# Expert phase, Pool engine: how the accumulating row scatters wait for their tile and for earlier scatters

A Trainium2 kernel in raw Bass, reviewed for correctness before it was run.

## The reference

~~~python
import numpy as np
import jax
import jax.numpy as jnp
def _softmax(x, axis=-1):
    return jax.nn.softmax(x, axis=axis)
def _gelu(x):
    return jax.nn.gelu(x, approximate=True)
def _silu(x):
    return jax.nn.silu(x)
def _sigmoid(x):
    return jax.nn.sigmoid(x)
def _layernorm(x, axis=-1, eps=1e-05):
    m = jnp.mean(x, axis=axis, keepdims=True)
    v = jnp.var(x, axis=axis, keepdims=True)
    return (x - m) / jnp.sqrt(v + eps)
def _scatter_add(tgt, idx, src, axis=0):
    return tgt.at[idx].add(src)
def _segment_sum(src, seg, n):
    return jax.ops.segment_sum(src, seg, n)
kernel_name = 'mk_early_fusion_d1_tok_img768_r4_62c36d'
def setup_inputs(seed: int=0):
    np.random.seed(seed)
    _w = jnp.asarray
    def _rec_inputs():
        import jax
        import jax.numpy as jnp
        _rk = jax.random.key(seed)
        x = -7.10856e-05 + 0.999911 * jax.random.normal(jax.random.fold_in(_rk, 1), (4, 32, 128, 128), jnp.float32)
        txt = -0.00271877 + 0.451779 * jax.random.normal(jax.random.fold_in(_rk, 2), (4, 128, 192), jnp.float32)
        return (x, txt)
    x, txt = _rec_inputs()
    def _L0_tok_setup():
        import jax, jax.numpy as jnp
        import numpy as np
        B, C, H, W = (8, 32, 128, 128)
        P = 8
        D = 128
        NH, DH = (8, 64)
        M = 512
        L = 2
        DOUT = 192
        INNER = NH * DH
        def _ln(x, g, b, eps=1e-05):
            mu = x.mean(-1, keepdims=True)
            xc = x - mu
            var = (xc * xc).mean(-1, keepdims=True)
            return xc * jax.lax.rsqrt(var + eps) * g + b
        def _forward(im, conv_w, conv_b, ln1_g, ln1_b, qkv_w, out_w, out_b, ln2_g, ln2_b, ff1_w, ff1_b, ff2_w, ff2_b, lnf_g, lnf_b, head_w, head_b):
            b, c, h, w = im.shape
            hp, wp = (h // P, w // P)
            patches = im.reshape(b, c, hp, P, wp, P)
            x = jnp.einsum('bchpwq,dcpq->bhwd', patches, conv_w)
            x = x.reshape(b, hp * wp, -1) + conv_b
            n = hp * wp
            scale = DH ** (-0.5)
            for i in range(ln1_g.shape[0]):
                y = _ln(x, ln1_g[i], ln1_b[i])
                qkv = y @ qkv_w[i]
                q, k, v = jnp.split(qkv, 3, axis=-1)
                to_heads = lambda t: t.reshape(b, n, NH, DH).transpose(0, 2, 1, 3)
                q, k, v = (to_heads(q), to_heads(k), to_heads(v))
                q = jax.nn.softmax(q, axis=-1) * scale
                k = jax.nn.softmax(k, axis=-2)
                ctx = jnp.einsum('bhnd,bhne->bhde', k, v)
                att = jnp.einsum('bhnd,bhde->bhne', q, ctx)
                att = att.transpose(0, 2, 1, 3).reshape(b, n, INNER)
                x = x + att @ out_w[i] + out_b[i]
                y = _ln(x, ln2_g[i], ln2_b[i])
                hdn = jax.nn.gelu(y @ ff1_w[i] + ff1_b[i], approximate=False)
                x = x + hdn @ ff2_w[i] + ff2_b[i]
            return _ln(x, lnf_g, lnf_b) @ head_w + head_b
        key = jax.random.key(seed)
        ks = iter(jax.random.split(key, 32))
        g = lambda shape, s=0.02: (jax.random.normal(next(ks), shape) * s).astype(jnp.float32)
        inp = {'im': jax.random.normal(next(ks), (B, C, H, W), dtype=jnp.float32), 'conv_w': g((D, C, P, P)), 'conv_b': jnp.zeros((D,), jnp.float32), 'ln1_g': jnp.ones((L, D), jnp.float32), 'ln1_b': jnp.zeros((L, D), jnp.float32), 'qkv_w': g((L, D, 3 * INNER)), 'out_w': g((L, INNER, D)), 'out_b': jnp.zeros((L, D), jnp.float32), 'ln2_g': jnp.ones((L, D), jnp.float32), 'ln2_b': jnp.zeros((L, D), jnp.float32), 'ff1_w': g((L, D, M)), 'ff1_b': jnp.zeros((L, M), jnp.float32), 'ff2_w': g((L, M, D)), 'ff2_b': jnp.zeros((L, D), jnp.float32), 'lnf_g': jnp.ones((D,), jnp.float32), 'lnf_b': jnp.zeros((D,), jnp.float32), 'head_w': g((D, DOUT)), 'head_b': jnp.zeros((DOUT,), jnp.float32)}
        return inp
    _L0_tok_all = _L0_tok_setup()
    _L0_tok_in = {k: v for k, v in _L0_tok_all.items() if k in ('conv_w', 'conv_b', 'ln1_g', 'ln1_b', 'qkv_w', 'out_w', 'out_b', 'ln2_g', 'ln2_b', 'ff1_w', 'ff1_b', 'ff2_w', 'ff2_b', 'lnf_g', 'lnf_b', 'head_w', 'head_b')}
    del _L0_tok_all
    def _L0_attn_setup():
        import jax, jax.numpy as jnp
        import numpy as np
        B, S, H, NH = (1, 512, 192, 12)
        HD = H // NH
        key = jax.random.key(seed)
        k0, k1, k2, k3 = jax.random.split(key, 4)
        BN = B * S
        return {'hidden_states': jax.random.normal(k0, (B, S, H), dtype=jnp.float32), 'g': jax.random.uniform(k1, (BN, BN), dtype=jnp.float32), 'attention_mask': jnp.zeros((B, S), dtype=jnp.float32), 'Wq': jax.random.normal(k2, (H, H), dtype=jnp.float32) * 0.02, 'bq': jnp.zeros((H,), dtype=jnp.float32), 'Wv': jax.random.normal(k3, (H, H), dtype=jnp.float32) * 0.02, 'bv': jnp.zeros((H,), dtype=jnp.float32)}
    _L0_attn_all = _L0_attn_setup()
    _L0_attn_in = {k: v for k, v in _L0_attn_all.items() if k in ('g', 'attention_mask', 'Wq', 'bq', 'Wv', 'bv')}
    del _L0_attn_all
    def _L0_ffn_setup():
        import jax, jax.numpy as jnp
        import numpy as np
        E = 16
        K = 4
        H = 192
        I = 384
        LIMIT = 7.0
        ALPHA = 1.702
        EPS = 1e-05
        def rmsnorm(x, scale):
            xf = x.astype(jnp.float32)
            inv = jax.lax.rsqrt(jnp.mean(xf * xf, axis=-1, keepdims=True) + EPS)
            return (xf * inv).astype(x.dtype) * scale
        def swiglu(x, limit=LIMIT, alpha=ALPHA):
            x_glu = x[..., ::2]
            x_lin = x[..., 1::2]
            x_glu = jnp.minimum(x_glu, limit)
            x_lin = jnp.clip(x_lin, -limit, limit)
            return x_glu * jax.nn.sigmoid(alpha * x_glu) * (x_lin + 1.0)
        key = jax.random.key(seed)
        ks = jax.random.split(key, 7)
        s = 0.02
        return {'x': jax.random.normal(ks[0], (2, 256, H), dtype=jnp.float32), 'norm_scale': jnp.ones((H,), dtype=jnp.float32), 'gate_w': jax.random.normal(ks[1], (E, H), dtype=jnp.float32) * s, 'gate_b': jnp.zeros((E,), dtype=jnp.float32), 'mlp1_w': jax.random.normal(ks[2], (E, 2 * I, H), dtype=jnp.float32) * s, 'mlp1_b': jax.random.normal(ks[3], (E, 2 * I), dtype=jnp.float32) * s, 'mlp2_w': jax.random.normal(ks[4], (E, H, I), dtype=jnp.float32) * s, 'mlp2_b': jax.random.normal(ks[5], (E, H), dtype=jnp.float32) * s}
    _L0_ffn_all = _L0_ffn_setup()
    _L0_ffn_in = {k: v for k, v in _L0_ffn_all.items() if k in ('norm_scale', 'gate_w', 'gate_b', 'mlp1_w', 'mlp1_b', 'mlp2_w', 'mlp2_b')}
    del _L0_ffn_all
    return {'x': x, 'txt': txt, 'L0_tok_conv_w': _L0_tok_in['conv_w'], 'L0_tok_conv_b': _L0_tok_in['conv_b'], 'L0_tok_ln1_g': _L0_tok_in['ln1_g'], 'L0_tok_ln1_b': _L0_tok_in['ln1_b'], 'L0_tok_qkv_w': _L0_tok_in['qkv_w'], 'L0_tok_out_w': _L0_tok_in['out_w'], 'L0_tok_out_b': _L0_tok_in['out_b'], 'L0_tok_ln2_g': _L0_tok_in['ln2_g'], 'L0_tok_ln2_b': _L0_tok_in['ln2_b'], 'L0_tok_ff1_w': _L0_tok_in['ff1_w'], 'L0_tok_ff1_b': _L0_tok_in['ff1_b'], 'L0_tok_ff2_w': _L0_tok_in['ff2_w'], 'L0_tok_ff2_b': _L0_tok_in['ff2_b'], 'L0_tok_lnf_g': _L0_tok_in['lnf_g'], 'L0_tok_lnf_b': _L0_tok_in['lnf_b'], 'L0_tok_head_w': _L0_tok_in['head_w'], 'L0_tok_head_b': _L0_tok_in['head_b'], 'L0_attn_g': _L0_attn_in['g'], 'L0_attn_attention_mask': _L0_attn_in['attention_mask'], 'L0_attn_Wq': _L0_attn_in['Wq'], 'L0_attn_bq': _L0_attn_in['bq'], 'L0_attn_Wv': _L0_attn_in['Wv'], 'L0_attn_bv': _L0_attn_in['bv'], 'L0_ffn_norm_scale': _L0_ffn_in['norm_scale'], 'L0_ffn_gate_w': _L0_ffn_in['gate_w'], 'L0_ffn_gate_b': _L0_ffn_in['gate_b'], 'L0_ffn_mlp1_w': _L0_ffn_in['mlp1_w'], 'L0_ffn_mlp1_b': _L0_ffn_in['mlp1_b'], 'L0_ffn_mlp2_w': _L0_ffn_in['mlp2_w'], 'L0_ffn_mlp2_b': _L0_ffn_in['mlp2_b']}
def reference(x, txt, L0_tok_conv_w, L0_tok_conv_b, L0_tok_ln1_g, L0_tok_ln1_b, L0_tok_qkv_w, L0_tok_out_w, L0_tok_out_b, L0_tok_ln2_g, L0_tok_ln2_b, L0_tok_ff1_w, L0_tok_ff1_b, L0_tok_ff2_w, L0_tok_ff2_b, L0_tok_lnf_g, L0_tok_lnf_b, L0_tok_head_w, L0_tok_head_b, L0_attn_g, L0_attn_attention_mask, L0_attn_Wq, L0_attn_bq, L0_attn_Wv, L0_attn_bv, L0_ffn_norm_scale, L0_ffn_gate_w, L0_ffn_gate_b, L0_ffn_mlp1_w, L0_ffn_mlp1_b, L0_ffn_mlp2_w, L0_ffn_mlp2_b):
    import jax
    import jax.numpy as jnp
    def _L0_tok_ref(im, conv_w, conv_b, ln1_g, ln1_b, qkv_w, out_w, out_b, ln2_g, ln2_b, ff1_w, ff1_b, ff2_w, ff2_b, lnf_g, lnf_b, head_w, head_b):
        import jax, jax.numpy as jnp
        import numpy as np
        B, C, H, W = (8, 32, 128, 128)
        P = 8
        D = 128
        NH, DH = (8, 64)
        M = 512
        L = 2
        DOUT = 192
        INNER = NH * DH
        def _ln(x, g, b, eps=1e-05):
            mu = x.mean(-1, keepdims=True)
            xc = x - mu
            var = (xc * xc).mean(-1, keepdims=True)
            return xc * jax.lax.rsqrt(var + eps) * g + b
        def _forward(im, conv_w, conv_b, ln1_g, ln1_b, qkv_w, out_w, out_b, ln2_g, ln2_b, ff1_w, ff1_b, ff2_w, ff2_b, lnf_g, lnf_b, head_w, head_b):
            b, c, h, w = im.shape
            hp, wp = (h // P, w // P)
            patches = im.reshape(b, c, hp, P, wp, P)
            x = jnp.einsum('bchpwq,dcpq->bhwd', patches, conv_w)
            x = x.reshape(b, hp * wp, -1) + conv_b
            n = hp * wp
            scale = DH ** (-0.5)
            for i in range(ln1_g.shape[0]):
                y = _ln(x, ln1_g[i], ln1_b[i])
                qkv = y @ qkv_w[i]
                q, k, v = jnp.split(qkv, 3, axis=-1)
                to_heads = lambda t: t.reshape(b, n, NH, DH).transpose(0, 2, 1, 3)
                q, k, v = (to_heads(q), to_heads(k), to_heads(v))
                q = jax.nn.softmax(q, axis=-1) * scale
                k = jax.nn.softmax(k, axis=-2)
                ctx = jnp.einsum('bhnd,bhne->bhde', k, v)
                att = jnp.einsum('bhnd,bhde->bhne', q, ctx)
                att = att.transpose(0, 2, 1, 3).reshape(b, n, INNER)
                x = x + att @ out_w[i] + out_b[i]
                y = _ln(x, ln2_g[i], ln2_b[i])
                hdn = jax.nn.gelu(y @ ff1_w[i] + ff1_b[i], approximate=False)
                x = x + hdn @ ff2_w[i] + ff2_b[i]
            return _ln(x, lnf_g, lnf_b) @ head_w + head_b
        return _forward(im, conv_w, conv_b, ln1_g, ln1_b, qkv_w, out_w, out_b, ln2_g, ln2_b, ff1_w, ff1_b, ff2_w, ff2_b, lnf_g, lnf_b, head_w, head_b)
    def _L0_attn_ref(hidden_states, g, attention_mask, Wq, bq, Wv, bv):
        import jax, jax.numpy as jnp
        import numpy as np
        B, S, H, NH = (1, 512, 192, 12)
        HD = H // NH
        hs = jnp.swapaxes(hidden_states, 0, 1)
        s, b, h = hs.shape
        BN = s * b
        q = hs @ Wq.T + bq
        v = hs @ Wv.T + bv
        q = jnp.swapaxes(q.reshape(s, b, NH, HD), 0, 1).reshape(NH, BN, HD)
        q = q / jnp.maximum(jnp.linalg.norm(q, axis=2, keepdims=True), 1e-12)
        v = jnp.swapaxes(v.reshape(s, b, NH, HD), 0, 1).reshape(BN, NH, HD)
        bool_mask = (attention_mask >= 0).reshape(-1, 1).astype(g.dtype)
        _g_masked = g * (bool_mask @ bool_mask.T)
        AB = jnp.einsum('hnd,hmd->hnm', q, q)
        AA = jnp.sum(q * q, axis=-1, keepdims=True)
        sim = -(AA - 2.0 * AB + jnp.swapaxes(AA, -1, -2)) * HD ** (-0.5)
        attn = jax.nn.softmax(sim, axis=-1)
        out = jnp.einsum('hnm,hmd->hnd', attn, jnp.swapaxes(v, 0, 1))
        out = out.reshape(b, s, NH, HD).reshape(b, s, h)
        return out
    def _L0_ffn_ref(x, norm_scale, gate_w, gate_b, mlp1_w, mlp1_b, mlp2_w, mlp2_b):
        import jax, jax.numpy as jnp
        import numpy as np
        E = 16
        K = 4
        H = 192
        I = 384
        LIMIT = 7.0
        ALPHA = 1.702
        EPS = 1e-05
        def rmsnorm(x, scale):
            xf = x.astype(jnp.float32)
            inv = jax.lax.rsqrt(jnp.mean(xf * xf, axis=-1, keepdims=True) + EPS)
            return (xf * inv).astype(x.dtype) * scale
        def swiglu(x, limit=LIMIT, alpha=ALPHA):
            x_glu = x[..., ::2]
            x_lin = x[..., 1::2]
            x_glu = jnp.minimum(x_glu, limit)
            x_lin = jnp.clip(x_lin, -limit, limit)
            return x_glu * jax.nn.sigmoid(alpha * x_glu) * (x_lin + 1.0)
        B, T, _ = x.shape
        t = rmsnorm(x, norm_scale)
        g = jnp.einsum('bth,eh->bte', t, gate_w) + gate_b
        top_vals, top_idx = jax.lax.top_k(g, K)
        route_w = jax.nn.softmax(top_vals, axis=-1)
        t_flat = t.reshape(B * T, H)
        idx_flat = top_idx.reshape(B * T, K)
        w_flat = route_w.reshape(B * T, K)
        onehot = jax.nn.one_hot(idx_flat, E, dtype=t_flat.dtype)
        comb = jnp.einsum('nke,nk->ne', onehot, w_flat)
        h = jnp.einsum('nh,ech->nec', t_flat, mlp1_w) + mlp1_b
        a = swiglu(h)
        y = jnp.einsum('nec,ehc->neh', a, mlp2_w) + mlp2_b
        out_flat = jnp.einsum('neh,ne->nh', y, comb)
        return x + out_flat.reshape(B, T, H)
    h = _L0_tok_ref(x, L0_tok_conv_w, L0_tok_conv_b, L0_tok_ln1_g, L0_tok_ln1_b, L0_tok_qkv_w, L0_tok_out_w, L0_tok_out_b, L0_tok_ln2_g, L0_tok_ln2_b, L0_tok_ff1_w, L0_tok_ff1_b, L0_tok_ff2_w, L0_tok_ff2_b, L0_tok_lnf_g, L0_tok_lnf_b, L0_tok_head_w, L0_tok_head_b)
    h = jnp.concatenate([h, txt], axis=1)
    h = h + _L0_attn_ref(_layernorm(h, axis=-1), L0_attn_g, L0_attn_attention_mask, L0_attn_Wq, L0_attn_bq, L0_attn_Wv, L0_attn_bv)
    h = h + _L0_ffn_ref(_layernorm(h, axis=-1), L0_ffn_norm_scale, L0_ffn_gate_w, L0_ffn_gate_b, L0_ffn_mlp1_w, L0_ffn_mlp1_b, L0_ffn_mlp2_w, L0_ffn_mlp2_b)
    return h
_drawn_inputs = setup_inputs
def setup_inputs(seed=0):
    import zlib
    import numpy as np
    out = dict(_drawn_inputs(seed))
    spreads = {'L0_tok_conv_b': (0.0, 0.1),
     'L0_tok_ln1_g': (1.0, 0.6),
     'L0_tok_ln1_b': (0.0, 0.8),
     'L0_tok_out_b': (0.0, 0.1),
     'L0_tok_ln2_g': (1.0, 0.6),
     'L0_tok_ln2_b': (0.0, 0.8),
     'L0_tok_ff1_b': (0.0, 0.328),
     'L0_tok_ff2_b': (0.0, 0.1),
     'L0_tok_lnf_g': (1.0, 0.2),
     'L0_tok_lnf_b': (0.0, 0.1),
     'L0_tok_head_b': (0.0, 0.1),
     'L0_attn_bq': (0.0, 2.0),
     'L0_attn_bv': (0.0, 0.1),
     'L0_ffn_norm_scale': (1.0, 0.6),
     'L0_ffn_gate_b': (0.0, 0.547)}
    factors = {'L0_tok_qkv_w': 8.0,
     'L0_tok_out_w': 8.0,
     'L0_attn_Wq': 64.0,
     'L0_ffn_gate_w': 2.715,
     'L0_ffn_mlp1_b': 24.711,
     'L0_ffn_mlp2_b': 7.488}
    for name, (base, spread) in spreads.items():
        noise = np.random.default_rng([zlib.crc32(name.encode()), seed]).standard_normal(out[name].shape)
        drawn = base * np.exp(spread * noise) if base else spread * noise
        out[name] = jnp.asarray(drawn.astype(out[name].dtype))
    for name, factor in factors.items():
        out[name] = (out[name] * factor).astype(out[name].dtype)
    return out
~~~

## The kernel before

This version passed the check below.

Parts that the change does not touch are left out, as marked.

~~~python
import concourse.bass as bass
from concourse import mybir
from contextlib import ExitStack
import math
P = 128
NB, NPIX, D, KT = 4, 256, 128, 16
NT_IMG = NB * NPIX // P
LAYERS, INNER, HD, MLP = 2, 512, 64, 512
NPAIR = INNER // P
C, NH, DH = 192, 12, 16
NT = 12
KEYB = 12
QS = 1536
CB = C - P
QG = 4
QW = QS // QG
STK = 52
STKW = 64
ROW2 = 64
E, TOPK, FF = 16, 4, 384
BUCKET = QS + P
BIAS_BANK = (3, 4, 5, 0, 1, 2)
SPARE = E * BUCKET
MT = (TOPK * QS - E) // P + E
NSPARE = MT - TOPK * NT
COMB = C + CB
TOKEN = COMB + E
RW = TOKEN + 1
NW = 4
W1C = 2 * FF + FF
HROW = P // 2
DUMP = NT * P
LANE = [("conv", 0)]
for _l in range(LAYERS):
    LANE += [(_s, _l) for _s in ("T", "A", "Q", "B", "K", "W", "C", "T", "D1", "D2")]
LANE += [("T", LAYERS), ("H", 0), ("PT", 0), ("PP", 0)]
FIRST_LANE = LANE + [("S0", 0), ("S1", 0), ("S2", 0)]
TEXT_LANE = [("N", 0), ("PT", 0), ("PP", 0)]
CLOSE = [("PT", 0, 0), ("PP", 0, None), ("D2", 1, 3), ("H", 0, 1), ("T", LAYERS, 2), ("PP", 0, 0), ("T", LAYERS, 3),
         ("PT", 0, 1), ("H", 0, 2), ("H", 0, 3), ("S0", 0, 0), ("PP", 0, 1), ("PT", 0, 2), ("PT", 0, 3),
         ("S1", 0, 0), ("S2", 0, 0), ("PP", 0, 2), ("PP", 0, 3)]
def schedule():
    lanes = [(len(LANE) - 5 + i, TEXT_LANE, None, (6 * i + 2, 6 * i + 5)) for i in range(2)]
    lanes += [(b, LANE if b else FIRST_LANE, b, (3 * b, 3 * b + 1)) for b in range(NB)]
    order = [(*lane[slot - start], b, tiles) for slot in range(len(LANE) + NB - 1)
             for start, lane, b, tiles in lanes if 0 <= slot - start < len(lane)]
    order[1:3] = [order[2], order[1]]
    names = [job[:3] for job in order]
    begin = names.index(("PP", 0, None), names.index(("PP", 0, None)) + 1)
    named = dict(zip(names[begin:], order[begin:]))
    order[begin:] = [named[name] for name in CLOSE]
    return order
NORMS = ("conv", "C", "D2", "H", "N")
ACC_JOBS = {"conv": 2, "A": 2, "K": 1, "C": 2, "D2": 2, "H": 2}
ACT_JOBS = {"T": 1, "A": 2, "D1": 2, "PT": 1, "PP": 2}
TOK_ACC, TOK_ACT = [sum(_jobs.get(_s, 0) for _s, *_ in schedule()) for _jobs in (ACC_JOBS, ACT_JOBS)]
def fusion_kernel(nc, patches, conv_w, cols, rows, qkv_w, out_w, ff1_w, ff2_w, head_w, txt,
                  wqv_a, wqv_b, gate_a, gate_b, nscale, w1_a, w1_b, w2, b2, out, xs):
    f32, f16, i32, u32 = mybir.dt.float32, mybir.dt.float16, mybir.dt.int32, mybir.dt.uint32
    ALU, ACT, AX = mybir.AluOpType, mybir.ActivationFunctionType, mybir.AxisListType
    ctx = ExitStack()
    with ctx:
        def sb(name, shape, dt=f32):
            return ctx.enter_context(nc.sbuf_tensor(name, shape, dt))
        def sem(name):
            return ctx.enter_context(nc.semaphore(name))
        ps = ctx.enter_context(nc.psum_tensor("ps", [P, 8 * 512], f32))
        def bank(i):
            return ps[:, i * 512:(i + 1) * 512]
        big = sb("big", [P, E * 2 * 768 + E * 3 * C])
        at = [0]
        def carve(n):
            at[0] += n
            return big[:, at[0] - n:at[0]]
        patch_sb = [carve(KT * NPIX).rearrange("p (k n) -> p k n", k=KT) for _ in range(NB)]
        convw_sb = carve(KT * D).rearrange("p (k d) -> p k d", k=KT)
        qkvw_sb = carve(LAYERS * 3 * INNER).rearrange("p (l n) -> p l n", l=LAYERS)
        outw_sb = carve(LAYERS * NPAIR * D).rearrange("p (l k d) -> p l k d", l=LAYERS, k=NPAIR)
        ff1w_sb = carve(LAYERS * MLP).rearrange("p (l n) -> p l n", l=LAYERS)
        ff2w_sb = carve(LAYERS * 4 * D).rearrange("p (l k d) -> p l k d", l=LAYERS, k=4)
        hnT_more = big[:, at[0]:at[0] + 2 * NPIX]
        k_tok = carve(NT_IMG * INNER).rearrange("p (t n) -> p t n", t=NT_IMG)
        mlp_hid = carve(4 * NT_IMG * P).rearrange("p (h n) -> p h n", h=4)
        yT = carve(NT_IMG * P)
        image_sb = [big[:, b * KT * NPIX:(b + 1) * KT * NPIX].rearrange("p (i n) -> p i n", i=4) for b in range(NB)]
        q_tok, v_tok = [[image_sb[t // 2][:, i, (t % 2) * INNER:(t % 2 + 1) * INNER] for t in range(NT_IMG)]
                        for i in range(2)]
        kT, qT = [[image_sb[b][:, i, :].rearrange("p (h n) -> p h n", h=NPAIR) for b in range(NB)] for i in (2, 3)]
        at[0] = 0
        v_perm = carve(NT * C).rearrange("p (t c) -> p t c", t=NT)
        w2_sb = carve(E * 3 * C)
        w1_tile = [carve(W1C) for _ in range(NW)]
        w1_t = [t[:, 0:768] for t in w1_tile]
        w1_h = [t[:, 768:W1C] for t in w1_tile]
        at[0] = NB * KT * NPIX
        stk = carve(NH * STKW + 8 * STKW).bitcast(f16)
        xt = [carve(RW) for _ in range(NW)]
        b1_rows = carve(P)[0:E * 6]
        b1_cols = carve(E * 6)
        t_row = [carve(RW) for _ in range(2)]
        probs4 = carve(QS)
        mid = sb("mid", [P, 8448 + NH * STKW])
        probs = [mid[:, i * QS:(i + 1) * QS] for i in range(3)] + [probs4]
        ab = mid[:, 3 * QS:5 * QS].bitcast(f16)
        keysT, qrysT = [[ab[:, (2 * i + k) * QS:(2 * i + k + 1) * QS] for i in range(2)] for k in range(2)]
        vhead = [mid[:, 5 * QS + i * KEYB * 32:5 * QS + (i + 1) * KEYB * 32]
                 .rearrange("p (k d) -> p k d", k=KEYB) for i in range(2)]
        key_flat, qry_flat = stk[:, 0:NH * P], stk[:, NH * P:(NH + 8) * P]
        key_both = key_flat.rearrange("p (h i c) -> p h i c", h=NH, i=2)
        key_tok = key_both[:, :, 0, :]
        qry_tok = qry_flat[:, 0:6 * P].rearrange("p (h c) -> p h c", h=NH)
        qry_more = qry_flat[:, 6 * P:8 * P].rearrange("p (j c) -> p j c", j=2)
        qry_late = qry_flat[:, 0:2 * P].rearrange("p (j c) -> p j c", j=2)[:, :, STKW:STKW + STK]
        x_res = mid[:, 0:1024].rearrange("p (t d) -> p t d", t=NT_IMG)
        x_nrm = mid[:, 1024:2048].rearrange("p (t d) -> p t d", t=NT_IMG)
        ctx_bd = mid[:, 2048:4096].rearrange("p (b k d) -> p b k d", b=NB, k=NPAIR)
        ctx_w = mid[:, 4096:6144].rearrange("p (b k d) -> p b k d", b=NB, k=NPAIR)
        wqva_sb = mid[:, 6144:6528]
        wqvb_sb = mid[0:CB + 1, 6528:6912]
        hnT_both = [t.rearrange("p (s n) -> p s n", s=2) for t in (mid[:, 6912:7424], hnT_more)]
        hnT = [[both[:, s, :] for s in range(2)] for both in hnT_both]
        h_nrm = [[mid[:, base + 192 * i:base + 192 + 192 * i] for i in range(2)] for base in (7424, 8752)]
        rows_sb = mid[:, 7808:7808 + 5 * D]
        done_e, done_t = [mid[:, E * i:E * (i + 1)] for i in range(2)]
        over = mid[:, 128:128 + E * NT].rearrange("p (e t) -> p e t", e=E)
        ej, sj, rowj, tmpj = [mid[:, 64 + i:65 + i] for i in range(4)]
        plan_cols = mid[:, 72:74]
        combT = mid[0:E, 2560:2560 + NT * P]
        b2_sb = mid[0:E, 8560:8560 + C]
        edges = mid[:, 8512:8512 + NT]
        w_all = mid[:, 6720:6720 + MT]
        tok_all = mid[:, 6784:6784 + MT]
        tok_idx = [mid[:, 6848 + i:6849 + i].bitcast(u32) for i in range(NW)]
        xtT = [mid[:, 384 + i * 256:640 + i * 256] for i in range(2)]
        glu = [mid[:, 896 + i * FF:1280 + i * FF] for i in range(2)]
        lin = [mid[:, 1664 + i * FF:2048 + i * FF] for i in range(2)]
        sig = [mid[:, 2432 + i * FF:2816 + i * FF] for i in range(2)]
        prod = [mid[:, 3200 + i * FF:3584 + i * FF] for i in range(2)]
        actv = [mid[:, 3968 + i * FF:4352 + i * FF] for i in range(2)]
        yt = [mid[:, 5504 + i * C:5696 + i * C] for i in range(NW)]
        v_dram = nc.dram_tensor("v_dram", (QS, C), f32, kind="Internal").ap()
        w1_cat = nc.dram_tensor("w1_cat", (E * P, W1C), f32, kind="Internal").ap()
        odd_sum = nc.dram_tensor("odd_sum", (DUMP + P, C), f32, kind="Internal").ap()
        sums = (out, odd_sum)
        h_res = sb("h_res", [P, NT, C])
        qv = sb("qv", [P, NT, 2 * C])
        cols_sb = sb("cols_sb", [P, 18])
        ident = sb("ident", [P, P])
        ones = sb("ones", [P, P])
        tri = sb("tri", [P, P], f16)
        ones16 = sb("ones16", [P, P], f16)
        zero_rows = sb("zero_rows", [P, RW])
        gatea_sb = sb("gatea_sb", [P, E])
        gateb_sb = sb("gateb_sb", [CB + 1, E])
        nscale_sb = sb("nscale_sb", [P, C])
        iota_e = sb("iota_e", [P, E])
        token_no = sb("token_no", [P, NT])
        bucket0 = sb("bucket0", [P, E])
        euler = sb("euler", [P, TOPK])
        phalf = sb("phalf", [P, NT])
        nhalf = sb("nhalf", [P, NT])
        stat, mv = [[sb(f"{name}{i}", [P, 2, n]) for i in range(2)] for name, n in (("stat", 6), ("mv", 2))]
        vps, rstd = [[sb(f"{name}{i}", [P, 2]) for i in range(2)] for name in ("vps", "rstd")]
        sq = sb("sq", [P, C])
        qn = sb("qn", [P, C])
        cnt, tiles_e, ends = [qn[:, 16 * i:16 * i + 16] for i in range(3)]
        ss = sb("ss", [P, NH])
        nrm = sb("nrm", [P, NH])
        nrmc = sb("nrmc", [P, NH])
        rn = sb("rn", [P, NH])
        aa = sb("aa", [P, NH])
        o_acc = sb("o_acc", [P, QW])
        knmax, ksum, krec, krec8 = [o_acc[:, 16 * i:16 * i + 16].rearrange("p (h b) -> p h b", h=NPAIR) for i in range(4)]
        qmax, qsum, qrec = [o_acc[:, 64 * i:64 * i + 64].rearrange("p (t h) -> p t h", t=NT_IMG) for i in range(1, 4)]
        o_rec = sb("o_rec", [P, 3, QG])
        o_nrm = sb("o_nrm", [P, C])
        headw_sb = o_nrm[:]
        ej_i, row_i, exrow_i = [o_nrm[0:1, MT * i:MT * (i + 1)].bitcast(i32) for i in range(3)]
        ln = sb("ln", [P, C])
        headb_sb = ln[:]
        ms = sb("ms", [P, 1])
        mse = sb("mse", [P, 1])
        rms = sb("rms", [P, 1])
        slot_u = [sb(f"slot_u{i}", [P, TOPK], u32) for i in range(2)]
        bank_mark = sb("bank_mark", [P, 1])
        tT = sb("tT", [P, 2 * P])
        logit = sb("logit", [P, E])
        top_i = sb("top_i", [P, 8], u32)
        top_f = sb("top_f", [P, TOPK])
        onehot = sb("onehot", [P, TOPK, E])
        mask = sb("mask", [P, E], f16)
        seen = sb("seen", [P, E], f16)
        slot_e = sb("slot_e", [P, E])
        slot_oh = sb("slot_oh", [P, TOPK, E])
        comb_all = sb("comb_all", [P, NT, E])
        gd = sb("gd", [P, TOPK])
        slot_f = gd
        wexp = sb("wexp", [P, TOPK])
        wsum = sb("wsum", [P, 1])
        wrec = sb("wrec", [P, 1])
        top8 = sb("top8", [P, 8])
        convw_in, patch0_in, patch1_in = [[sem(f"{name}{q}") for q in range(4)] for name in ("convw_in", "patch0_in", "patch1_in")]
        patch_in = [None, None] + [sem(f"patch_in{b}") for b in range(2, NB)]
        rows_in, tokw_in = sem("rows_in"), sem("tokw_in")
        small_in, cols_in, qkvw_in, headb_in = sem("small_in"), sem("cols_in"), sem("qkvw_in"), sem("headb_in")
        xbias_ready = sem("xbias_ready")
        consts_ready = sem("consts_ready")
        pool_step = sem("pool_step")
        dve_step = sem("dve_step")
        acc_ready, acc_taken = sem("acc_ready"), sem("acc_taken")
        act_ready, act_taken = sem("act_ready"), sem("act_taken")
        kt_ready, kt_taken = sem("kt_ready"), sem("kt_taken")
        kmax_ready = sem("kmax_ready")
        trq_ready, trq_taken = sem("trq_ready"), sem("trq_taken")
        trk_ready, trk_taken = sem("trk_ready"), sem("trk_taken")
        ctxw_ready, ctxw_taken = sem("ctxw_ready"), sem("ctxw_taken")
        mv_ready, rstd_ready = sem("mv_ready"), sem("rstd_ready")
        y_ready = sem("y_ready")
        qexp_ready, qrec_ready, qnorm_ready = sem("qexp_ready"), sem("qrec_ready"), sem("qnorm_ready")
        w_in = sem("w_in")
        scores_ready, probs_ready, probs_used = sem("scores_ready"), sem("probs_ready"), sem("probs_used")
        stack_ready, stack_in, tr_ready, tr_taken = sem("stack_ready"), sem("stack_in"), sem("tr_ready"), sem("tr_taken")
        vhead_ready = sem("vhead_ready")
        v_out, v_in = sem("v_out"), sem("v_in")
        ss_ready, nrm_ready = sem("ss_ready"), sem("nrm_ready")
        oacc_ready = sem("oacc_ready")
        onrm_ready, h_ready = sem("onrm_ready"), sem("h_ready")
        lmv_ready, lrstd_ready = sem("lmv_ready"), sem("lrstd_ready")
        ms_ready, rms_ready = sem("ms_ready"), sem("rms_ready")
        t_ready, mask_ready, slots_ready = sem("t_ready"), sem("mask_ready"), sem("slots_ready")
        rows_out = [sem("rows_out0"), sem("rows_out1")]
        base_ready = sem("base_ready")
        plan_cols_ready, plan_ready = sem("plan_cols_ready"), sem("plan_ready")
        spare_zero, buckets_zero = sem("spare_zero"), sem("buckets_zero")
        x_in, x_read = [sem(f"x_in{q}") for q in range(NW)], sem("x_read")
        b2_in, x_copied = sem("b2_in"), sem("x_copied")
        b1_in = sem("b1_in")
        w1_in, w1_joined = [sem(f"w1_in{q}") for q in range(NW)], sem("w1_joined")
        xT_ready = sem("xT_ready")
        h_done, glu_ready, lin_ready, sig_ready = sem("h_done"), sem("glu_ready"), sem("lin_ready"), sem("sig_ready")
        prod_ready, actv_ready = sem("prod_ready"), sem("actv_ready")
        y_psum, y_sb = sem("y_psum"), sem("y_sb")
        y_ready2, y_out = sem("y_ready2"), [sem("y_out0"), sem("y_out1")]
        zero_sums, sums_joined = sem("zero_sums"), sem("sums_joined")
        gd_ready, wexp_ready, token_ready = sem("gd_ready"), sem("wexp_ready"), sem("token_ready")
        combT_psum, combT_ready = sem("combT_psum"), sem("combT_ready")
        bias_psum, bias_added = sem("bias_psum"), sem("bias_added")
        out_init, plan_consts = sem("out_init"), sem("plan_consts")
        NCONST = 17
        def head_base(n):
            return 4 * n - 6 if not isinstance(n, int) or n >= 2 else 1
        def held_wait(eng, s, value):
            if not isinstance(value, int):
                value = eng.snap(value)
                eng.wait_ge(consts_ready, NCONST)
            eng.wait_ge(s, value)
        class Chain:
            def __init__(self, eng, s):
                self.eng, self.sem, self.base, self.n = eng, s, 0, 0
            def __call__(self, ins, held=False):
                self.n += 1
                ins.then_inc(self.sem, 1)
                (held_wait if held else type(self.eng).wait_ge)(self.eng, self.sem, self.base + self.n)
            def rebase(self, base):
                self.base, self.n = base, 0
        DVE_STEPS = 23
        POOL_STEPS = 2
# ... lines 268 to 371 left out
        def _(pool):
            step = Chain(pool, pool_step)
            nc.gpsimd.memset(ident[:], 0.0).then_inc(consts_ready, 1)
            nc.gpsimd.memset(ones[:], 1.0).then_inc(consts_ready, 1)
            nc.gpsimd.memset(ones16[:], 1.0).then_inc(consts_ready, 1)
            pool.wait_ge(consts_ready, 3)
# ... lines 378 to 404 left out
                nc.gpsimd.tensor_tensor(r[:, 0:n], v[:, 0:n], nhalf[:, 0:n], ALU.pow).then_inc(rstd_ready, 1)
            def norm_root(n):
                pool.wait_ge(ss_ready, n + 1)
                nc.gpsimd.tensor_tensor(nrm[:], ss[:], phalf[:, 0:NH], ALU.pow).then_inc(nrm_ready, 1)
            norms, qs, jobs = 0, 0, 0
            for stage, l, b, tiles in schedule():
                jobs += ACC_JOBS.get(stage, 0)
                if stage == "K":
                    ctx_jobs = jobs
                if stage == "PT" and tiles[0] == 2:
                    pool.wait_ge(acc_taken, ctx_jobs)
                    nc.gpsimd.memset(key_both[:, :, :, 50:52], -0.5).then_inc(consts_ready, 1)
                    nc.gpsimd.memset(key_both[:, :, :, STK:STKW], 0.0).then_inc(consts_ready, 1)
                    nc.gpsimd.memset(qry_tok[:, :, STK:STKW], 0.0).then_inc(consts_ready, 1)
                    nc.gpsimd.memset(qry_more[:, :, STK:P], 0.0).then_inc(consts_ready, 1)
                    nc.gpsimd.memset(qry_tok[:, :, 48:50], -0.5).then_inc(consts_ready, 1)
                    for i, t in enumerate(hnT[1]):
                        pool.wait_ge(consts_ready, NCONST + 5 + i)
                        nc.gpsimd.memset(t[CB:CB + 1, P:2 * P], 1.0).then_inc(consts_ready, 1)
                    pool.wait_ge(consts_ready, NCONST + 7)
                if stage == "S0":
                    norm_root(0)
                if stage == "S1":
                    norm_root(1)
                if stage == "T" and l < LAYERS:
                    pool.wait_ge(y_ready, t_norm[b])
                    off = D * (1 + l) if before_attention[b] else D * (3 + l)
                    before_attention[b] = not before_attention[b]
                    x = x_res[:, 2 * b:2 * b + 2, :]
                    nc.gpsimd.tensor_tensor(x, x, rows_sb[:, off:off + D].unsqueeze(1).broadcast_to([P, 2, D]),
                                            ALU.add).then_inc(xbias_ready, 1)
                if stage == "Q":
                    for t in (2 * b, 2 * b + 1):
                        qs += 1
                        pool.wait_ge(qrec_ready, qs)
                        v = q_tok[t].rearrange("p (h d) -> p h d", h=8)
                        nc.gpsimd.tensor_tensor(v, v, qrec[:, t, :].unsqueeze(2).broadcast_to([P, 8, HD]),
                                                ALU.mult).then_inc(qnorm_ready, 1)
                if stage in NORMS:
                    ln_rstd(norms, 2)
                    norms += 1
                    t_norm[b] = norms
            pool.wait_ge(acc_taken, TOK_ACC)
            pool.wait_ge(act_taken, TOK_ACT)
            for r in range(2):
                step(nc.gpsimd.memset(vhead[r][:, :, 16:32], 0.0))
                step(nc.gpsimd.memset(vhead[r][:, :, 16:17], 1.0))
            def head_v(n, r):
                nc.gpsimd.tensor_copy(vhead[r][:, :, 0:DH], v_perm[:, :, bass.ds(n * DH, DH)]).then_inc(vhead_ready, 1)
            def route(r):
                pool.wait_ge(onrm_ready, r + 1)
                hr = h_res[:, bass.ds(r, 1), :].rearrange("p a c -> p (a c)")
                nc.gpsimd.tensor_tensor(hr, hr, o_nrm[:], ALU.add).then_inc(h_ready, 1)
            def route2(r):
                held_wait(pool, lmv_ready, r + 1)
                step(nc.gpsimd.tensor_scalar(vps[0][:, 0:1], mv[0][:, 0, 1:2], 1e-5, None, ALU.add))
                nc.gpsimd.tensor_tensor(rstd[0][:, 0:1], vps[0][:, 0:1], nhalf[:, 0:1], ALU.pow).then_inc(lrstd_ready, 1)
                held_wait(pool, ms_ready, r + 1)
                step(nc.gpsimd.tensor_scalar(mse[:], ms[:], 1.0 / C, 1e-5, ALU.mult, ALU.add))
                nc.gpsimd.tensor_tensor(rms[:], mse[:], nhalf[:, 0:1], ALU.pow).then_inc(rms_ready, 1)
            def base_add(r):
                hr = h_res[:, bass.ds(r, 1), :].rearrange("p a c -> p (a c)")
                nc.gpsimd.tensor_tensor(hr, hr, ln[:], ALU.add).then_inc(base_ready, 1)
            def weights(r):
                held_wait(pool, gd_ready, r + 1)
                nc.gpsimd.tensor_tensor(wexp[:], euler[:], gd[:], ALU.pow).then_inc(wexp_ready, 1)
            def scatter(r, par):
                held_wait(pool, slots_ready, r + 1)
                for k in range(TOPK):
                    nc.gpsimd.indirect_dma_start(
                        xs[:, :], bass.IndirectOffsetOnAxis(ap=slot_u[par][:, k:k + 1], axis=0),
                        t_row[par][:], None).then_inc(rows_out[par], 16)
            def pool_head(n, par, old=True, prep2=True):
                pool.wait_ge(oacc_ready, n)
                head_v(n + 1, 1 - par)
                if old:
                    weights(n - 2)
                if prep2:
                    norm_root(n + 2)
                route(n - 1)
                route2(n - 1)
                base_add(n - 1)
                if old:
                    scatter(n - 2, par)
            pool.wait_ge(v_in, 16 * NB)
            head_v(0, 0)
            pool.wait_ge(buckets_zero, 16 * E)
            head_v(1, 1)
            norm_root(2)
            pool_head(1, 1, old=False)
            before = step.n
            with pool.Fori(0, 4) as i:
                for p in (0, 1):
                    step.rebase(i * (2 * POOL_STEPS) + (before + POOL_STEPS * p))
                    pool_head(i * 2 + (2 + p), p)
                    assert step.n == POOL_STEPS, step.n
            step.rebase(before + 8 * POOL_STEPS)
            pool_head(NT - 2, 0, prep2=False)
            nc.gpsimd.iota(edges, pattern=[[P, NT]], base=0, channel_multiplier=0,
                           allow_small_or_imprecise_dtypes=True).then_inc(plan_consts, 1)
            route(NT - 2)
            weights(NT - 3)
            route2(NT - 2)
            base_add(NT - 2)
            scatter(NT - 3, 1)
            weights(NT - 2)
            route(NT - 1)
            route2(NT - 1)
            scatter(NT - 2, 0)
            weights(NT - 1)
            base_add(NT - 1)
            scatter(NT - 1, 1)
            def add_rows(j, q, before):
                r = q % 2
                if before is not None:
                    held_wait(pool, y_out[r], before)
                held_wait(pool, y_ready2, j + 1)
                nc.gpsimd.indirect_dma_start(
                    sums[r], bass.IndirectOffsetOnAxis(ap=tok_idx[q], axis=0), yt[q], None,
                    compute_op=ALU.add).then_inc(y_out[r], 16)
            pool.wait_ge(out_init, 16)
            add_rows(0, 0, None)
            pool.wait_ge(zero_sums, 16)
            add_rows(1, 1, None)
            add_rows(2, 2, 16)
            add_rows(3, 3, 16)
            with pool.Fori(1, MT // NW) as i:
                for q in range(NW):
                    add_rows(i * NW + q, q, i * 32 + q // 2 * 16)
            for j in range(MT // NW * NW, MT):
                add_rows(j, j % NW, j // 2 * 16)
            pool.wait_ge(y_out[0], 16 * (MT // 2 + 1))
            pool.wait_ge(y_out[1], 16 * (MT // 2))
            pool.dma_start(out[0:DUMP, :].rearrange("(a b) c -> a (b c)", b=6),
                           odd_sum[0:DUMP, :].rearrange("(a b) c -> a (b c)", b=6),
                           max_dma_last_dim=4608, accum_op=ALU.add).then_inc(sums_joined, 16)
        @block.tensor
        def _(pe):
            acc, acts, kts = [0], [0], [0]
            def acc_job():
                if acc[0] >= 2:
                    pe.wait_ge(acc_taken, acc[0] - 1)
                acc[0] += 1
                return bank((acc[0] - 1) % 2)
            def act_job():
                if acts[0] >= 2:
                    pe.wait_ge(act_taken, acts[0] - 1)
                acts[0] += 1
                return bank(2 + (acts[0] - 1) % 2)
            b7 = bank(7)
            pe.wait_ge(consts_ready, NCONST)
            trks, trqs, ctxws = 0, 0, 0
            norms, qs, pts = 0, 0, 0
            norm_of, t_job, kt_of, v_job, trk_of, trq_of, ctx_job, ctxw_of, hid_job, pt_of, half_of = ({} for _ in range(11))
            for stage, l, b, tiles in schedule():
                mine = (2 * b, 2 * b + 1) if b is not None else ()
                if stage == "conv" and b < 2:
                    tile = [acc_job()[:, 0:D] for s in range(2)]
                    for k in range(KT):
                        if k * 4 % KT == 0:
                            pe.wait_ge(convw_in[k * 4 // KT], 16)
                            pe.wait_ge((patch0_in, patch1_in)[b][k * 4 // KT], 16)
                        for s in range(2):
                            last = nc.tensor.matmul(tile[s], patch_sb[b][:, k, s * P:s * P + P], convw_sb[:, k, :],
                                                    start=(k == 0), stop=(k == KT - 1))
                            if k == KT - 1:
                                last.then_inc(acc_ready, 1)
                if stage == "conv" and b >= 2:
                    pe.wait_ge(patch_in[b], 16)
                    for s in range(2):
                        o = acc_job()[:, 0:D]
                        for k in range(KT):
                            last = nc.tensor.matmul(o, patch_sb[b][:, k, s * P:s * P + P], convw_sb[:, k, :],
                                                    start=(k == 0), stop=(k == KT - 1))
                        last.then_inc(acc_ready, 1)
                if stage == "T":
                    pe.wait_ge(y_ready, norm_of[b])
                    o = act_job()
                    for s in range(2):
                        last = nc.tensor.transpose(o[:, s * P:(s + 1) * P], x_nrm[:, 2 * b + s, :], ident[:])
                    last.then_inc(act_ready, 1)
                    t_job[b] = acts[0]
                if stage == "A":
                    if b == 0 and l == 0:
                        pe.wait_ge(qkvw_in, 16)
                    pe.wait_ge(act_taken, t_job[b])
                    for hp in range(2):
                        if kts[0] >= 2:
                            pe.wait_ge(kt_taken, kts[0] - 1)
                        o = bank(4 + kts[0] % 2)
                        kts[0] += 1
                        for s in range(2):
                            h = 2 * hp + s
                            last = nc.tensor.matmul(o[:, s * NPIX:(s + 1) * NPIX],
                                                    qkvw_sb[:, l, INNER + h * P:INNER + (h + 1) * P],
                                                    yT[:, b * NPIX:(b + 1) * NPIX], start=True, stop=True)
                        last.then_inc(kt_ready, 1)
                    kt_of[b] = kts[0]
                    for t in mine:
                        o = act_job()
                        nc.tensor.matmul(o, yT[:, t * P:(t + 1) * P], qkvw_sb[:, l, 2 * INNER:3 * INNER],
                                         start=True, stop=True).then_inc(act_ready, 1)
                        o = acc_job()
                        nc.tensor.matmul(o, yT[:, t * P:(t + 1) * P], qkvw_sb[:, l, 0:INNER],
                                         start=True, stop=True).then_inc(acc_ready, 1)
                    v_job[b] = acts[0]
                if stage == "B":
                    pe.wait_ge(kt_taken, kt_of[b])
                    for t in mine:
                        if trks:
                            pe.wait_ge(trk_taken, trks)
                        if ctxws:
                            pe.wait_ge(ctxw_taken, ctxws)
                        for h in range(NPAIR):
                            last = nc.tensor.transpose(bank(7)[:, h * P:(h + 1) * P], kT[b][:, h, (t % 2) * P:(t % 2 + 1) * P],
                                                       ident[:])
                        last.then_inc(trk_ready, 1)
                        trks += 1
                        qs += 1
                        pe.wait_ge(qnorm_ready, qs)
                        if trqs:
                            pe.wait_ge(trq_taken, trqs)
                        for h in range(NPAIR):
                            last = nc.tensor.transpose(bank(6)[:, h * P:(h + 1) * P], q_tok[t][:, h * P:(h + 1) * P], ident[:])
                        last.then_inc(trq_ready, 1)
                        trqs += 1
                    trq_of[b] = trqs
                    trk_of[b] = trks
                if stage == "W":
                    pe.wait_ge(tokw_in, 16 * 4)
                    pe.wait_ge(acc_taken, ctx_job[b])
                    pe.wait_ge(trk_taken, trks)
# ... lines 637 to 707 left out
            SETS = [ps[:, 0:QS], ps[:, QS:2 * QS]]
# ... lines 709 to 905 left out
        def _(act):
# ... lines 907 to 960 left out
            SETS = [ps[:, 0:QS], ps[:, QS:2 * QS]]
# ... lines 962 to 989 left out
            def swish(j, r):
# ... lines 991 to 993 left out
                nc.scalar.activation(sig[r], glu[r], ACT.Silu, scale=1.702).then_inc(sig_ready, 1)
            def y_tile(j, q, before=None):
                held_wait(act, x_copied, j + 1)
                if before is not None:
                    act.wait_ge(y_out[q % 2], before)
                act.wait_ge(y_psum, j + 1)
                nc.scalar.activation(yt[q], bank(5 + q % 2)[:, 0:C], ACT.Identity, scale=w_all[:, bass.ds(j, 1)]).then_inc(y_sb, 1)
                nc.scalar.activation(tok_idx[q], tok_all[:, bass.ds(j, 1)], ACT.Identity).then_inc(y_ready2, 1)
            def two_tiles(j, q):
                swish(j, 0)
# ... lines 1004 to 1028 left out
        def _(dve):
# ... lines 1030 to 1197 left out
            def output(r, job):
# ... lines 1199 to 1202 left out
                nc.vector.tensor_tensor(dst, src[:, :, :, 0:DH], o_rec[:].unsqueeze(3).broadcast_to([P, 3, QG, DH]),
                                        ALU.mult).then_inc(onrm_ready, 1)
                nc.vector.tensor_copy(bank_mark[:], ones[:, 0:1]).then_inc(tr_taken, 1)
            def norm_stats(r, par):
                hr = h_res[:, bass.ds(r, 1), :].rearrange("p a c -> p (a c)")
# ... lines 1208 to 1230 left out
            def choose(r, job):
                dve.wait_ge(tr_ready, job + 1)
                nc.vector.tensor_copy(logit[:], b7[:, 0:E]).then_inc(tr_taken, 1)
                held_wait(dve, tr_taken, job + 1)
                step(nc.vector.max(top8[:], logit[:]))
                nc.vector.tensor_scalar(gd[:], top8[:, 0:TOPK], top8[:, 0:1], None, ALU.subtract).then_inc(gd_ready, 1)
                step(nc.vector.max_index(top_i[:], top8[:], logit[:]))
                step(nc.vector.tensor_copy(top_f[:], top_i[:, 0:TOPK]))
                step(nc.vector.tensor_tensor(onehot[:], iota_e[:].unsqueeze(1).broadcast_to([P, TOPK, E]),
                                             top_f[:].unsqueeze(2).broadcast_to([P, TOPK, E]), ALU.is_equal))
                with nc.allow_low_precision(reason="a sum of zeros and ones"):
                    nc.vector.reduce_sum(mask[:], onehot[:].rearrange("p k e -> p e k"), AX.X).then_inc(mask_ready, 1)
            def place(r, par, job):
# ... lines 1244 to 1277 left out
            dve_head(1, 1, 0, old=False)
            before = step.n
            with dve.Fori(0, 4) as i:
                for p in (0, 1):
                    step.rebase(i * (2 * DVE_STEPS) + (before + DVE_STEPS * p))
                    dve_head(i * 2 + (2 + p), p, i + p)
                    assert step.n == DVE_STEPS, step.n
            step.rebase(before + 8 * DVE_STEPS)
            dve_head(NT - 2, 0, (NT - 3) // 2, prep2=False)
            base = head_base(NT - 1)
# ... lines 1288 to 1315 left out
            step(nc.vector.reduce_sum(tiles_e, over, AX.X))
            step(nc.vector.tensor_tensor_scan(ends, ones[:, 0:E], tiles_e, 0.0, ALU.mult, ALU.add))
            step(nc.vector.tensor_scalar(done_e, ends, token_no[:, 0:1], None, ALU.is_le))
            step(nc.vector.reduce_sum(ej, done_e, AX.X))
# ... lines 1320 to 1330 left out
            dve.wait_ge(tr_taken, base + 6)
            nc.vector.tensor_copy(bank_mark[:], ones[:, 0:1]).then_inc(plan_ready, 1)
            dve.wait_ge(base_ready, NT)
            for t in range(0, NT, 2):
# ... lines 1335 to 1362 left out
def kernel(**inputs):
# ... lines 1364 to 1401 left out
    args = [nc.dram_tensor(n, v.shape, mybir.dt.from_np(v.dtype), kind="ExternalInput").ap() for n, v in arrays.items()]
    f32 = mybir.dt.float32
    out = nc.dram_tensor("out", (DUMP + P, C), f32, kind="ExternalOutput").ap()
    xs = nc.dram_tensor("expert_in", (SPARE + NSPARE * P, RW), f32, kind="Internal").ap()
# ... lines 1406 to 1409 left out
~~~

## The change

Each call of `add_rows` adds one finished expert tile into `out` or `odd_sum` with an indirect accumulating DMA on the Pool queue. The change drops the snapped `held_wait` form, with its extra wait on `consts_ready`, and waits directly on `y_out[r]` and `y_ready2`. A one-column Pool copy into `row_mark` follows the two waits, so that an ordinary engine instruction stands between them and the DMA. The scatter's operands, targets and semaphore counts stay the same.

~~~diff
--- before.py
+++ after.py
@@ -131,8 +131,9 @@
         w_all = mid[:, 6720:6720 + MT]
         tok_all = mid[:, 6784:6784 + MT]
         tok_idx = [mid[:, 6848 + i:6849 + i].bitcast(u32) for i in range(NW)]
         xtT = [mid[:, 384 + i * 256:640 + i * 256] for i in range(2)]
+        row_mark = mid[:, 3200:3201]
         glu = [mid[:, 896 + i * FF:1280 + i * FF] for i in range(2)]
         lin = [mid[:, 1664 + i * FF:2048 + i * FF] for i in range(2)]
         sig = [mid[:, 2432 + i * FF:2816 + i * FF] for i in range(2)]
         prod = [mid[:, 3200 + i * FF:3584 + i * FF] for i in range(2)]
@@ -516,10 +517,11 @@
             scatter(NT - 1, 1)
             def add_rows(j, q, before):
                 r = q % 2
                 if before is not None:
-                    held_wait(pool, y_out[r], before)
-                held_wait(pool, y_ready2, j + 1)
+                    pool.wait_ge(y_out[r], before)
+                pool.wait_ge(y_ready2, j + 1)
+                nc.gpsimd.tensor_copy(row_mark, ones[:, 0:1])
                 nc.gpsimd.indirect_dma_start(
                     sums[r], bass.IndirectOffsetOnAxis(ap=tok_idx[q], axis=0), yt[q], None,
                     compute_op=ALU.add).then_inc(y_out[r], 16)
             pool.wait_ge(out_init, 16)
~~~

## The check

The check is the build for the chip, then a run in the instruction-level simulator with its race detector on. The run must end, and the outputs must be finite and agree with the reference within bounds. The ways it can end:

A. it passes
B. a data race: two accesses to the same memory (SBUF, PSUM or DRAM) that nothing orders, a PSUM bank conflict among them
C. a semaphore race: a wait that different increments can meet, or an increment or clear that is not ordered with a wait and can change what the wait sees
D. deadlock or hang: instructions wait on each other for ever, whether the build finds the cycle, the simulator stops, or the run times out
E. NaN or inf turns up in an output or on the way
F. wrong values: finite, but they differ from the reference by more than the check allows
G. a read of memory that was never written or still holds another tile's data, or an access out of bounds
H. the build refuses the kernel: no space, an operand or instruction that the hardware rules do not allow, or a check of the builder such as low-precision accumulation
I. the chip stops the program with an error

## The review, before the run

The change adds one new write, so the first question is where `row_mark` lives and who else uses those bytes.

**Address of `row_mark`.** It is `mid[:, 3200:3201]`. The neighbouring views, with FF = 384, are:
- `glu`: 896 to 1664
- `lin`: 1664 to 2432
- `sig`: 2432 to 3200
- `prod`: starts at `mid[:, 3200 + i * FF:...]`, so `prod[0]` is 3200 to 3584 and `prod[1]` is 3584 to 3968
- `actv`: 3968 to 4736

Column 3200 is past the end of `sig[1]`, but it is the first column of `prod[0]` on all 128 partitions. Columns just after `tok_idx` (6848 to 6851) overlap no expert-phase view shown, so the alias was not forced.

**Who uses `prod[0]`.** The Pool block's expert part is `add_rows` and the closing DMA that adds `odd_sum` into `out`, and ACT writes `sig`, `yt` and `tok_idx`. If the SwiGLU products pass through `prod[0]`, as the name `prod_ready` suggests, they belong to code not shown, perhaps the Vector engine. The two buffers would alternate, so `prod[0]` would serve every even tile.

**What orders the two.** `add_rows(j)` waits for `y_ready2 >= j + 1`. That follows tile j's own matmul, so any use of `prod[0]` by tile j is finished before the copy.

Nothing covers the following even tiles. `nc.gpsimd.tensor_copy(row_mark, ones[:, 0:1])` carries no `then_inc`, so no engine can wait for it.

Until the closing DMA's `sums_joined`, the only later signal from Pool is the DMA's `y_out[r]`. ACT consumes it in `y_tile` before reusing `yt[q]`, which is four tiles later. Even granting Pool program order from copy to DMA, that wait for tile j comes at `y_tile(j+4)`. It cannot hold back any products that tile j+2 stores there.

Take j = 0. Pool passes `y_ready2 >= 1` and writes column 3200. Meanwhile the expert pipeline proceeds to tile 2 and, if the products are kept there, would write and read `prod[0]`, with no edge between the two. Odd tiles hit the same column: `add_rows(1)` would then also race tile 2. If the copy landed between such a product write and its read, element 0 of the activation would be built from 1.0 on every row. The detector should report the unordered pair before any output comparison.

**Checked and found safe**
- Counts: MT = 6128 // 128 + 16 = 63. Even tiles number 32 and odd tiles 31, matching the final waits of 512 and 496.
- Loop: at i = 1, q = 0 the wait is 32, meaning tiles 0 and 2. Tail j = 61 waits for 480, which is 30 odd tiles.
- Register-valued waits without `held_wait` already exist, for example `pool.wait_ge(oacc_ready, n)` and `act.wait_ge(y_psum, j + 1)`. The build should accept the new ones.
- Deadlock: the same thresholds are waited on, and only waits on the long-met `consts_ready` disappear.
- `tok_idx[q]` and `yt[q]`: both waits still precede the DMA in Pool program order. `y_ready2` follows ACT's writes, in the same form as before.
- `ones` is set up at the start and waited for through `consts_ready`. The copy is float32 SBUF to SBUF on 128 partitions, which is legal on Pool.
- Repeated writes of `row_mark` by Pool: each core rewrites only its own partitions. The Trainium skill's "GPSIMD Engine Reference" says each core owns sixteen, so this adds no cross-core hazard.
- `combT` also covers column 3200 on partitions 0 to 15. It belongs to the earlier bias phase, and Pool waits `out_init` before its first scatter.

The line that deserves the least trust is `row_mark = mid[:, 3200:3201]`, together with its unsignalled writer.

Chances: A 6%, B 86%, C 2%, D 1%, E 0.5%, F 3%, G 0.5%, H 1%, I 0%.

Forecast: B

## The result

The version failed with a data race.

~~~text
RaceCondition: Single-core race (core 0)
WRITE(mid) without proper synchronization with prior op WRITE(mid) which is Pool instruction #278, but this WRITE is only synchronized with Pool instructions through #273.
Prior Instruction I-1074 :  PL TensorCopy wait:S[y_ready2]>=1 out=[dt.float32@mid_set+3200:[[9216, 128], [1, 1]]] in=[dt.float32@ones_set:[[128, 128], [1, 1]]] 
Current Instruction I-1080 :  PL TensorCopy wait:S[y_ready2]>=2 out=[dt.float32@mid_set+3200:[[9216, 128], [1, 1]]] in=[dt.float32@ones_set:[[128, 128], [1, 1]]] 
~~~

## The repair

A later version passed the same check. Against the failing version:

~~~diff
--- before.py
+++ after.py
@@ -126,19 +126,18 @@
         ej, sj, rowj, tmpj = [mid[:, 64 + i:65 + i] for i in range(4)]
         plan_cols = mid[:, 72:74]
         combT = mid[0:E, 2560:2560 + NT * P]
         b2_sb = mid[0:E, 8560:8560 + C]
         edges = mid[:, 8512:8512 + NT]
         w_all = mid[:, 6720:6720 + MT]
         tok_all = mid[:, 6784:6784 + MT]
         tok_idx = [mid[:, 6848 + i:6849 + i].bitcast(u32) for i in range(NW)]
         xtT = [mid[:, 384 + i * 256:640 + i * 256] for i in range(2)]
-        row_mark = mid[:, 3200:3201]
         glu = [mid[:, 896 + i * FF:1280 + i * FF] for i in range(2)]
         lin = [mid[:, 1664 + i * FF:2048 + i * FF] for i in range(2)]
         sig = [mid[:, 2432 + i * FF:2816 + i * FF] for i in range(2)]
         prod = [mid[:, 3200 + i * FF:3584 + i * FF] for i in range(2)]
         actv = [mid[:, 3968 + i * FF:4352 + i * FF] for i in range(2)]
         yt = [mid[:, 5504 + i * C:5696 + i * C] for i in range(NW)]
         v_dram = nc.dram_tensor("v_dram", (QS, C), f32, kind="Internal").ap()
         w1_cat = nc.dram_tensor("w1_cat", (E * P, W1C), f32, kind="Internal").ap()
         odd_sum = nc.dram_tensor("odd_sum", (DUMP + P, C), f32, kind="Internal").ap()
@@ -511,22 +510,25 @@
             weights(NT - 2)
             route(NT - 1)
             route2(NT - 1)
             scatter(NT - 2, 0)
             weights(NT - 1)
             base_add(NT - 1)
             scatter(NT - 1, 1)
             def add_rows(j, q, before):
                 r = q % 2
+                ready = j + 1
+                if not isinstance(j, int):
+                    before, ready = pool.snap(before), pool.snap(ready)
+                    pool.wait_ge(consts_ready, NCONST)
                 if before is not None:
                     pool.wait_ge(y_out[r], before)
-                pool.wait_ge(y_ready2, j + 1)
-                nc.gpsimd.tensor_copy(row_mark, ones[:, 0:1])
+                pool.wait_ge(y_ready2, ready)
                 nc.gpsimd.indirect_dma_start(
                     sums[r], bass.IndirectOffsetOnAxis(ap=tok_idx[q], axis=0), yt[q], None,
                     compute_op=ALU.add).then_inc(y_out[r], 16)
             pool.wait_ge(out_init, 16)
             add_rows(0, 0, None)
             pool.wait_ge(zero_sums, 16)
             add_rows(1, 1, None)
             add_rows(2, 2, 16)
             add_rows(3, 3, 16)
~~~

## Which parts matter

Each of these was run through the same check:

- only the part of the repair at lines 520 to 523 (from `if before is not None:`) of the failing version: passed the check

## Why

The tool objects to two Pool instructions, both of them the added line `nc.gpsimd.tensor_copy(row_mark, ones[:, 0:1])`. Each writes `mid_set+3200`, which is `row_mark = mid[:, 3200:3201]`, on 128 partitions. The pair is a write against a write on the same engine.

The waits printed with them identify the calls. `add_rows` waits `pool.wait_ge(y_ready2, j + 1)`. The prior instruction carries `S[y_ready2]>=1`, so it is j = 0, the call `add_rows(0, 0, None)`. The current one carries `S[y_ready2]>=2`, so it is j = 1, the call `add_rows(1, 1, None)`.

Nothing signalled orders the second copy after the first:
- The copy has no `then_inc`, so no semaphore counts its completion.
- Both calls pass `before` as `None`, so neither waits on `y_out`. Even the completion of the first scatter is not waited for before the second copy.
- `y_ready2` is incremented by the Activation engine when it has made `tok_idx[q]`. The copy contributes nothing to that count.
- `pool.wait_ge(zero_sums, 16)` stands between the two calls, but the copy does not increment that semaphore either.

The second copy is therefore ordered only with older Pool work. The tool says this as "only synchronized with Pool instructions through #273", while the first copy is #278. Position in Pool's own stream is not accepted as an order between two writes of the same bytes.

The kernel already follows that rule elsewhere. The two overlapping fills, `step(nc.gpsimd.memset(vhead[r][:, :, 16:32], 0.0))` and `step(nc.gpsimd.memset(vhead[r][:, :, 16:17], 1.0))`, each go through `Chain`. `Chain` increments `pool_step` and waits for it.

The line of the repair that removes the fault is the deletion of the `tensor_copy`. Without the copy nothing in `add_rows` writes column 3200, so both accesses in the message disappear. This cures the reported fault, because the accesses are gone and not merely hidden.

The run with only the part at lines 520 to 523 passed. That decides that deleting the definition of `row_mark` is unnecessary; it is an unused view once the copy is gone. That part replaces the whole wait sequence, and its new wait uses `ready`, so the lines that set `ready` must belong to it.

The new snap lines cannot have ordered the reported pair. They run only under `if not isinstance(j, int)`, and j is the plain integer 0 or 1 in these two calls. They change only the calls inside the `Fori` loop.

The evidence does not settle whether those snap lines, with their `consts_ready` wait, are needed for another reason. Deleting the copy alone, with the plain waits kept, was not run. The overlap of `row_mark` with the first column of `prod[0]` could not have raced, because no instruction in the kernel writes or reads `prod`.

## On a chip

The reported pair is probably harmless on a chip: both copies write the same 1.0, and the Trainium skill's "GPSIMD Engine Reference" says each Q7 core serves its own sixteen partitions and starts the next instruction as soon as it finishes its share of the last. The same column is also `prod[0]`'s first, but no instruction in this kernel writes or reads `prod[0]`, so the copy has no product there to corrupt.

## The review in hindsight

The letter was right. Of what the review trusted least, the unsignalled writer was at fault; the choice of address played no part in the reported pair, which was a different one from the pair forecast. The review forecast the copy against the products in `prod[0]`; the tool reported the copy of one `add_rows` call against the copy of the next.

The review considered that very pair and cleared it: "Repeated writes of `row_mark` by Pool: each core rewrites only its own partitions." This answered what the hardware would do. The check asks whether a wait or an explicit drain orders these two Pool copies, and the review assumed without checking that Pool program order would count as well.

The review already held the missing fact when it wrote that the copy "carries no `then_inc`, so no engine can wait for it." Pool itself is one of those engines. The `Chain` helper, which increments and waits on Pool's own `pool_step` between the overlapping `vhead` memsets, showed that this kernel signals even same-engine rewrites.

The `prod[0]` overlap is real as an address. Its race was not shown by the run.

## What to carry to other kernels

When a filler or marker instruction is added with a fixed destination, compare it with its own next execution as well as with other engines. On an engine other than TensorE, if neither it nor a later compute instruction of its engine has an increment that is waited for before the next write of the same bytes, and no drain stands between, nothing orders that write; the race detector here did not accept Pool's program order instead. Keep apart two questions: whether the hardware would give the right value, and whether the check sees an order. A pair that is harmless on the first can still fail the second.
